# A change to a kernel

A Trainium2 kernel in Tile for eight cores. Each change is traced through the code before it is run; then its result is given, and at the end why.

## The inputs

From the reference program:

~~~python
kernel_name = 'mk_flamingo_gated_d1_seqx_r4_5069a5'
~~~

The reference program's inputs, by name, type and shape, before any split over the cores:

~~~text
x: bfloat16 [8, 512, 256]
ctx_1024: bfloat16 [8, 512, 256]
g_xattn: bfloat16 [1]
g_ffn: bfloat16 [1]
L0_xattn_Wq: bfloat16 [256, 256]
L0_xattn_Wkv: bfloat16 [32, 256]
L0_xattn_Wc: bfloat16 [256, 256]
L0_ffn_gate_w: bfloat16 [256, 8]
L0_ffn_w1: bfloat16 [8, 256, 1024]
L0_ffn_b1: bfloat16 [8, 1024]
L0_ffn_w2: bfloat16 [8, 1024, 256]
L0_ffn_b2: bfloat16 [8, 256]
~~~

## The kernel

This version passes the check below. Parts that the changes do not touch are left out, as marked.

~~~python
import contextlib
import concourse.bass as bass
import concourse.tile as tile
from concourse import mybir
from concourse.libnrt import PhysicalAddress
from concourse.replica_groups import get_dma_mask_from_physical, logical_to_physical_core_id
F32 = mybir.dt.float32
BF = mybir.dt.bfloat16
U32 = mybir.dt.uint32
AF = mybir.ActivationFunctionType
OP = mybir.AluOpType
AX = mybir.AxisListType
CAP = 96
EPS = 1e-5
BANKS = {"L": 3, "S": 2, "O": 2, "V": 1}
def input_shard_spec():
    b = ("core_a", "core_b", "hbm")
    return {"x": (b, None, None), "ctx_1024": (b, None, None)}
def kernel(tc, ins, outs):
    nc = tc.nc
    out = outs[0]
    V, A, G, T, S = nc.vector, nc.scalar, nc.gpsimd, nc.tensor, nc.sync
# ... lines 23 to 31 left out
    ):
        def sb(shape, dt, name, pool=act, **k):
            return pool.tile(shape, dt, name=name, **k)
        def pt(tag, shape, dt=F32, name=None):
            return ps.tile(shape, dt, name=name or ("p" + tag), tag=tag, bufs=BANKS[tag])
# ... lines 37 to 42 left out
        b1r = sb([64, 128], BF, "b1r")
        b2 = sb([8, 256], BF, "b2")
        gg = sb([128, 2], BF, "gg")
        tg = sb([128, 2], F32, "tg")
        tmp1 = sb([128, 1], F32, "tmp1")
        V.memset(tmp1[:], 0.0)
        cin = ins["ctx_1024"][0].rearrange("(p t) d -> p t d", t=4)
        S.dma_start(out=wq[:], in_=ins["L0_xattn_Wq"].rearrange("(k p) d -> p k d", p=128))
        A.dma_start(out=c_sb[:, 0:2, :], in_=cin[:, 0:2, :])
        S.dma_start(out=c_sb[:, 2:4, :], in_=cin[:, 2:4, :])
        A.dma_start(out=x_sb[:], in_=ins["x"][0].rearrange("(p t) d -> p t d", t=4))
        A.activation(tmp1[:], tmp1[:], AF.Exp)
        S.dma_start(out=wkv[:], in_=ins["L0_xattn_Wkv"][:, :])
        S.dma_start(out=wc[:], in_=ins["L0_xattn_Wc"].rearrange("(k p) d -> p k d", p=128))
        S.dma_start(out=gg[:, 0:1], in_=ins["g_xattn"][None, :].to_broadcast([128, 1]))
        S.dma_start(out=gg[:, 1:2], in_=ins["g_ffn"][None, :].to_broadcast([128, 1]))
        S.dma_start(out=gw[:], in_=ins["L0_ffn_gate_w"].rearrange("(k p) e -> p k e", p=128))
        S.dma_start(out=b1r[:], in_=ins["L0_ffn_b1"].rearrange("e (f p) -> (e f) p", p=128))
        S.dma_start(out=b2[:], in_=ins["L0_ffn_b2"][:, :])
# ... lines 62 to 70 left out
        ident = sb([128, 128], BF, "ident", cst)
        tri0 = sb([128, 128], BF, "tri0", cst)
        tri = sb([128, 128], BF, "tri", cst)
        onesb = sb([128, 128], BF, "onesb", cst)
# ... lines 75 to 78 left out
        G.affine_select(out=ident[:], in_=onesb[:], compare_op=OP.is_equal, fill=0.0, base=0,
                        pattern=[[-1, 128]], channel_multiplier=1)
        G.affine_select(out=tri0[:], in_=onesb[:], compare_op=OP.is_gt, fill=0.0, base=0,
                        pattern=[[1, 128]], channel_multiplier=-1)
        G.affine_select(out=tri[:], in_=tri0[:], compare_op=OP.not_equal, fill=-256.0, base=0,
                        pattern=[[-1, 128]], channel_multiplier=1)
        iota = sb([128, 256], BF, "iota", cst)
        G.iota(iota[:, 0:192], pattern=[[1, 192]], base=-256, channel_multiplier=0,
               allow_small_or_imprecise_dtypes=True)
        G.iota(iota[:, 192:256], pattern=[[1, 64]], base=-128, channel_multiplier=0,
               allow_small_or_imprecise_dtypes=True)
        iota8 = sb([128, 2, 2, 8], F32, "iota8", cst)
        G.iota(iota8[:], pattern=[[0, 4], [1, 8]], base=0, channel_multiplier=0,
               allow_small_or_imprecise_dtypes=True)
        hm = sb([128, 8], F32, "hm", cst)
        hmt = sb([128, 8], F32, "hmt", cst)
        G.affine_select(out=hmt[:], in_=onesf[:, 0:8], compare_op=OP.is_ge, fill=0.0, base=0,
                        pattern=[[-16, 8]], channel_multiplier=1)
        G.affine_select(out=hm[:], in_=hmt[:], compare_op=OP.is_ge, fill=0.0, base=15,
                        pattern=[[16, 8]], channel_multiplier=-1)
        nhalf = sb([128, 4], F32, "nhalf", cst)
        G.memset(nhalf[:], -0.5)
        v1 = sb([128, 34], BF, "v1")
        G.memset(v1[:], 0.0)
        idcs = []
        for hf in range(2):
            idc = sb([128, 272], BF, f"idc{hf}")
            G.tensor_copy(idc[:, 0:128], ident[:])
            G.tensor_copy(idc[:, 144:272], ident[:])
            idcs.append(idc)
        def rstd_of(mv, n, name):
            rs = sb([128, n], F32, name + "rs")
            ve = sb([128, n], F32, name + "ve")
            V.tensor_scalar(ve[:], mv[:, :, 1], EPS, None, op0=OP.add)
            G.tensor_tensor(rs[:], ve[:], nhalf[:, 0:n], op=OP.pow)
            return rs
        warm_ps = pt("V", [128, 512], name="warm")
        wsrc = sb([128, 512], BF, "wsrc", cst)
        V.memset(wsrc[:], 1.0)
        for i in range(6):
            T.matmul(warm_ps[:], lhsT=onesb[:], rhs=wsrc[:], start=True, stop=True)
        pid = nc.partition_id(engines=[mybir.EngineType.SP, mybir.EngineType.Pool])
        wqcs = [sb([128, 256], BF, f"wqc{k}") for k in range(2)]
        mvqs = [sb([128, 2], F32, f"mvq{k}") for k in range(2)]
        sts = [sb([128, 6], F32, "stq", wrk) for k in range(2)]
        for k in range(2):
            V.bn_stats(sts[k][:], wq[:, k, :])
        for k in range(2):
            V.bn_aggr(mvqs[k][:], sts[k][:])
        for k in range(2):
            V.tensor_scalar(wqcs[k][:], wq[:, k, :], mvqs[k][:, 0:1], None, op0=OP.subtract)
        def transposes(src, tag):
            ps2 = [pt(tag, [128, 512], BF, name="tr") for d in range(2)]
            for d in range(2):
                for t in range(4):
                    T.transpose(ps2[d][:, t * 128:(t + 1) * 128], src[:, t, d * 128:(d + 1) * 128], ident[:])
            return ps2
        cT_ps = transposes(c_sb, "S")
        w_ps = pt("L", [128, 2, 288], BF, name="wkvq")
        for d in range(2):
            T.transpose(w_ps[:, d, 256:288], wkv[:, d * 128:(d + 1) * 128], ident[0:32, 0:32])
        for k in range(2):
            for d in range(2):
                T.transpose(w_ps[:, d, k * 128:(k + 1) * 128], wq[:, k, d * 128:(d + 1) * 128], ident[:])
        xr_ps = transposes(x_sb, "L")
        cTs = [sb([128, 512], BF, f"cT{d}") for d in range(2)]
        A.copy(cTs[0][:], cT_ps[0][:])
        V.tensor_copy(cTs[1][:], cT_ps[1][:])
        wqT = sb([128, 2, 256], BF, "wqT")
        wkvT = sb([128, 2, 144], BF, "wkvT")
        A.copy(wqT[:], w_ps[:, :, 0:256])
        V.tensor_copy(wkvT[:, :, 0:128].rearrange("p k (r i) -> p k r i", r=8),
                      w_ps[:, :, None, 256:272].to_broadcast([128, 2, 8, 16]))
        V.tensor_copy(wkvT[:, :, 128:144], w_ps[:, :, 272:288])
        gks = [sb([128, 512], BF, f"gk{m}") for m in range(2)]
        xrs = [sb([128, 512], BF, f"xr{m}") for m in range(2)]
        g_ps = [pt("O", [128, 512]) for m in range(2)]
        mvs = [sb([128, 2, 2], F32, f"mv1_{hf}") for hf in range(2)]
        def stats1(t):
            st = sb([128, 6], F32, "st1", wrk)
            V.bn_stats(st[:], x_sb[:, t, :])
            V.bn_aggr(mvs[t // 2][:, t % 2, :], st[:])
        for m in range(2):
            for k in range(2):
                T.matmul(g_ps[m][:], lhsT=wqcs[k][:, m * 128:(m + 1) * 128], rhs=cTs[k][:], start=(k == 0), stop=(k == 1))
        A.copy(xrs[0][:], xr_ps[0][:])
        V.tensor_copy(xrs[1][:], xr_ps[1][:])
        A.copy(gks[0][:], g_ps[0][:])
        stats1(0)
        V.tensor_copy(gks[1][:], g_ps[1][:])
        rss = {}
        def rstd1(hf):
            rss[hf] = rstd_of(mvs[hf], 2, f"a{hf}")
        nmxs = [sb([128, 1], F32, f"nmx{t}") for t in range(4)]
        ssums = [sb([128, 3], F32, "ssum0"), sb([128, 1], F32, "ssum1")]
        sgns = [sb([128, 512], BF, f"sgn{t}") for t in range(4)]
        tiess = [sb([128, 3], F32, "ties0"), sb([128, 1], F32, "ties1")]
        rws = [sb([128, 3], BF, "rw0"), sb([128, 1], BF, "rw1")]
        scs = [pt("L", [128, 512], name="sc") for t in range(3)] + [pt("V", [128, 512], name="sc")]
        def score(t, k):
            T.matmul(scs[t][:], lhsT=xrs[k][:, t * 128:(t + 1) * 128], rhs=gks[k][:], start=(k == 0), stop=(k == 1))
        def sign(t):
            V.tensor_reduce(nmxs[t][:], scs[t][:], axis=AX.X, op=OP.max, negate=True)
            A.activation(sgns[t][:], scs[t][:], AF.Sign, bias=nmxs[t][:], accum_out=ssums[t // 3][:, t % 3:t % 3 + 1])
        def tie(c):
            V.tensor_scalar(tiess[c][:], ssums[c][:], 512.0, None, op0=OP.add)
            with nc.allow_low_precision("0/1 row weights"):
                V.reciprocal(rws[c][:], tiess[c][:])
        kp = sb([128, 4, 128], BF, "kp")
        vp = sb([128, 4, 16], F32, "vp")
        kv_pss = []
        def kvproj(jj):
            kv_ps = pt("S", [128, 2, 256])
            for j in range(2):
                jb = jj * 2 + j
                for k in range(2):
                    T.matmul(kv_ps[:, j, 0:144], lhsT=cTs[k][:, jb * 128:(jb + 1) * 128], rhs=wkvT[:, k, :],
                             start=(j == 0 and k == 0), stop=(j == 1 and k == 1), skip_group_check=True)
            kv_pss.append(kv_ps)
        xhs = [sb([128, 2, 256], BF, f"xh{hf}") for hf in range(2)]
        def normx(t):
            hf, c = divmod(t, 2)
            V.tensor_scalar(xhs[hf][:, c, :], x_sb[:, t, :], mvs[hf][:, c, 0:1], rss[hf][:, c:c + 1],
                            op0=OP.subtract, op1=OP.mult)
        xTs = [sb([128, 2, 256], BF, f"xT{hf}") for hf in range(2)]
        qTs = [sb([128, 2, 256], BF, f"qT{hf}") for hf in range(2)]
        xTp = {}
        def xtrans(hf):
            xTp[hf] = pt("S", [128, 2, 2, 128], BF)
            for t in range(2):
                for d in range(2):
                    T.transpose(xTp[hf][:, d, t, :], xhs[hf][:, t, d * 128:(d + 1) * 128], ident[:])
        def qproj(hf):
            q_ps = pt("S", [128, 2, 256])
            for m in range(2):
                for k in range(2):
                    T.matmul(q_ps[:, m, :], lhsT=wqT[:, k, m * 128:(m + 1) * 128], rhs=xTs[hf][:, k, :],
                             start=(m == 0 and k == 0), stop=(m == 1 and k == 1), skip_group_check=True)
            A.copy(qTs[hf][:], q_ps[:])
        wcT = sb([128, 2, 256], BF, "wcT")
        b1T = sb([128, 64], F32, "b1T")
        gwc = sb([128, 2, 8], BF, "gwc")
        htg = sb([128, 2], F32, "htg")
        score(0, 0)
        score(1, 0)
        kvproj(0)
        score(0, 1)
        score(1, 1)
        kvproj(1)
        score(2, 0)
        score(2, 1)
        score(3, 0)
        score(3, 1)
        stats1(1)
        rstd1(0)
        for jj in range(2):
            A.copy(kp[:, jj * 2:jj * 2 + 2, :], kv_pss[jj][:, :, 0:128])
            if jj == 0:
                sign(0)
        A.copy(vp[:, 0:2, :], kv_pss[0][:, :, 128:144])
        sign(1)
        A.copy(vp[:, 2:4, :], kv_pss[1][:, :, 128:144])
        sign(2)
        sign(3)
        normx(0)
        normx(1)
        tie(0)
        xtrans(0)
        V.tensor_copy(xTs[0][:], xTp[0][:].rearrange("p d t c -> p d (t c)"))
        tie(1)
        cn_ps = pt("L", [128, 4])
        def counts(t):
            rw = rws[t // 3][:, t % 3:t % 3 + 1]
            T.matmul(cn_ps[:], lhsT=onesb[:], rhs=rw.to_broadcast([128, 4]), start=(t == 0), stop=False,
                     skip_group_check=True)
            for j in range(4):
                T.matmul(cn_ps[:, j:j + 1], lhsT=sgns[t][:, j * 128:(j + 1) * 128], rhs=rw,
                         start=False, stop=(j == 3 and t == 3), skip_group_check=True)
        for t in range(3):
            counts(t)
        wcT_ps = pt("O", [128, 2, 256], BF)
        for k in range(2):
            for d in range(2):
                T.transpose(wcT_ps[:, d, k * 128:(k + 1) * 128], wc[:, k, d * 128:(d + 1) * 128], ident[:])
        counts(3)
        cnt = sb([128, 4], F32, "cnt")
        mskf = sb([128, 4], F32, "mskf")
        mskb = sb([128, 4], BF, "mskb")
        V.tensor_scalar(mskb[:], cn_ps[:], 1e-3, None, op0=OP.is_gt)
        A.activation(tg[:], gg[:], AF.Tanh)
        rk_ps = pt("L", [128, 4])
        T.matmul(rk_ps[:], lhsT=tri[:], rhs=mskb[:], start=True, stop=False, skip_group_check=True)
        for j in range(1, 4):
            T.matmul(rk_ps[:, j:4], lhsT=onesb[:], rhs=mskb[:, 0:4 - j], start=False, stop=(j == 3), skip_group_check=True)
        rk = sb([128, 4], F32, "rk")
        V.tensor_copy(rk[:], rk_ps[:])
        qproj(0)
        A.copy(cnt[:], cn_ps[:])
        G.tensor_copy(mskf[:], mskb[:])
        A.activation(wcT[:], wcT_ps[:], AF.Copy, scale=tg[:, 0:1])
        b1_ps = pt("O", [128, 64], BF)
        T.transpose(b1_ps[:], b1r[:], ident[0:64, 0:64])
        A.copy(b1T[:], b1_ps[:])
        Ps = [sb([128, 256], BF, f"P{j}") for j in range(4)]
        for j in range(4):
            V.tensor_scalar(Ps[j][:], iota[:], rk[:, j:j + 1], None, op0=OP.is_equal)
        kT_ps = pt("L", [128, 192])
        for j in range(4):
            T.matmul(kT_ps[:], lhsT=kp[:, j, :], rhs=Ps[j][:, 0:192], start=(j == 0), stop=(j == 3))
        kTb = sb([128, 320], BF, "kTb")
        ksts = [sb([128, 384], BF, f"kst{r}") for r in range(4)]
        def kmask(r):
            a, b = 2 * r, 2 * r + 1
            V.tensor_scalar(ksts[r][:, 0:192], kTb[:, 0:192], hm[:, a:a + 1], None, op0=OP.mult)
            V.tensor_scalar(ksts[r][:, 192:384], kTb[:, 128:320], hm[:, b:b + 1], None, op0=OP.mult)
        V.tensor_scalar(ksts[0][:, 0:192], kT_ps[:], hm[:, 0:1], None, op0=OP.mult)
        A.activation(ksts[0][:, 192:256], kT_ps[:, 128:192], AF.Copy, scale=hm[:, 1:2])
        A.activation(ksts[0][:, 256:384], kT_ps[:, 0:128], AF.Copy, scale=hm[:, 1:2])
        V.tensor_copy(kTb[:, 0:192], kT_ps[:])
        V.tensor_copy(kTb[:, 192:320], kTb[:, 0:128])
        for r in range(1, 4):
            kmask(r)
        vx = sb([128, 4, 17], BF, "vx")
        V.tensor_tensor(vx[:, :, 0:16], vp[:], cnt[:, :, None].to_broadcast([128, 4, 16]), op=OP.mult)
        V.tensor_copy(vx[:, :, 16], cnt[:])
        v0 = sb([128, 17], BF, "v0")
        def values():
            v_ps = pt("S", [128, 2, 17])
            for s in range(2):
                for j in range(4):
                    T.matmul(v_ps[:, s, :], lhsT=Ps[j][:, s * 128:(s + 1) * 128], rhs=vx[:, j, :],
                             start=(s == 0 and j == 0), stop=(s == 1 and j == 3), skip_group_check=True)
            V.tensor_copy(v0[:], v_ps[:, 0, :])
            V.tensor_copy(v1[0:64, 0:17], v_ps[0:64, 1, :])
            V.tensor_copy(v1[64:128, 17:34], v_ps[64:128, 1, :])
        def gates():
            gm_ps = pt("S", [128, 8])
            for k in range(2):
                T.matmul(gm_ps[:], lhsT=mean[:], rhs=gw[:, k, :], start=(k == 0), stop=(k == 1))
            V.tensor_tensor(gwc[:], gw[:], gm_ps[:, None, :].to_broadcast([128, 2, 8]), op=OP.subtract)
            V.tensor_scalar(htg[:, 0:1], tg[:, 1:2], 0.5, None, op0=OP.mult)
            V.tensor_scalar(htg[:, 1:2], tg[:, 1:2], -0.5, None, op0=OP.mult)
        o_bfs = [sb([128, 2, 2, 128], BF, f"o_bf{hf}") for hf in range(2)]
        oTs = [sb([128, 2, 2, 128], BF, f"oT{hf}") for hf in range(2)]
        opvs = {}
        exs = {}
        def qk(hf, m, g, i):
            q = qTs[hf][:, m, :]
            if i == 0:
                exs[hf, m, g] = sb([128, 6, 256], BF, "ex", wrk)
# ... lines 329 to 338 left out
            A.activation(ex[:, 2 * i:2 * i + 2, :], lg[:], AF.Exp, scale=0.25)
        def pv(hf, m, g):
            ex = exs[hf, m, g]
            if g == 0:
                opvs[hf, m] = pt("VO"[m], [128, 2, 8, 17], name="opv")
            opv = opvs[hf, m]
            for i in range(2):
                r = 2 * g + i
                for t in range(2):
                    tt = slice(t * 128, (t + 1) * 128)
                    dst = opv[:, t, 2 * r:2 * r + 2, :]
                    T.matmul(dst, lhsT=ex[:, 2 * i, tt], rhs=v1[:], start=(r == 0 and t == 0), stop=False,
                             skip_group_check=True)
                    T.matmul(dst[:, 0, :], lhsT=ex[:, 2 * i + 1, tt], rhs=v0[:], start=False, stop=False,
                             skip_group_check=True)
                    T.matmul(dst[:, 1, :], lhsT=ex[:, 4 + i, tt], rhs=v0[:], start=False, stop=(r == 3 and t == 1),
                             skip_group_check=True)
        def norm(hf, m):
            opv = opvs[hf, m]
            rec = sb([128, 2, 8], F32, "rec", wrk)
            V.reciprocal(rec[:], opv[:, :, :, 16])
            V.tensor_tensor(o_bfs[hf][:, m].rearrange("p t (h i) -> p t h i", h=8),
                            opv[:, :, :, 0:16], rec[:, :, :, None].to_broadcast([128, 2, 8, 16]), op=OP.mult)
        def otrans(hf, m):
            oT_ps = pt("S", [128, 2, 128], BF)
            for t in range(2):
                T.transpose(oT_ps[:, t, :], o_bfs[hf][:, m, t, :], ident[:])
            V.tensor_copy(oTs[hf][:, m], oT_ps[:])
        res = {}
        accs = {}
        def outproj(hf, d):
            if d == 0:
                accs[hf] = pt("O" if hf < 2 else "V", [128, 2, 256], name=f"acc{hf}")
                for t in range(2):
                    T.matmul(accs[hf][:, t, :], lhsT=ident[:], rhs=x_sb[:, hf % 2 * 2 + t, :], start=(t == 0), stop=False,
                             skip_group_check=True)
            for t in range(2):
                T.matmul(accs[hf][:, t, :], lhsT=oTs[hf][:, d, t, :], rhs=wcT[:, d, :], start=False, stop=False,
                         skip_group_check=True)
        R = {}
        def r_copy(hf):
            R[hf] = r = {}
            r["xw"] = xw = sb([128, 2, 256], BF, f"xw{hf}")
            V.tensor_copy(xw[:], accs[hf][:])
            r["mv"] = sb([128, 2, 2], F32, f"mv{hf}")
        def r_stats(hf, t):
            st = sb([128, 6], F32, "st2", wrk)
            V.bn_stats(st[:], accs[hf][:, t, :])
            V.bn_aggr(R[hf]["mv"][:, t, :], st[:])
        def r_trans(hf):
            r = R[hf]
            r["x2T_ps"] = x2T_ps = pt("S", [128, 2, 2, 128], BF)
            for t in range(2):
                for d in range(2):
                    T.transpose(x2T_ps[:, d, t, :], r["xw"][:, t, d * 128:(d + 1) * 128], ident[:])
        def r_evac(hf):
            r = R[hf]
            r["x2T"] = x2T = sb([128, 2, 2, 128], BF, f"x2T{hf}")
            V.tensor_copy(x2T[:], r["x2T_ps"][:])
        def r_rstd(hf):
            r = R[hf]
            r["rs"] = rstd_of(r["mv"], 2, f"b{hf}")
        def r_gate(hf):
            r = R[hf]
            gl_ps = pt("S", [128, 2, 8])
            for t in range(2):
                for d in range(2):
                    T.matmul(gl_ps[:, t, :], lhsT=r["x2T"][:, d, t, :], rhs=gwc[:, d, :], start=(t == 0 and d == 0),
                             stop=(t == 1 and d == 1), skip_group_check=True)
            gl = sb([128, 2, 8], F32, f"gl{hf}")
            V.tensor_copy(gl[:], gl_ps[:])
            mxs = [sb([128, 8], F32, f"mx{hf}{t}") for t in range(2)]
            ix = sb([128, 2, 8], U32, f"ix{hf}")
            for t in range(2):
                V.max(mxs[t][:], gl[:, t, :])
            for t in range(2):
                V.max_index(ix[:, t, :], mxs[t][:], gl[:, t, :])
            r["eq"] = eq = sb([128, 2, 2, 8], BF, f"eq{hf}")
            V.tensor_tensor(eq[:], iota8[:], ix[:, :, 0:2, None].to_broadcast([128, 2, 2, 8]), op=OP.is_equal)
            r["Mb"] = Mb = sb([128, 2, 8], BF, f"Mb{hf}")
            V.tensor_tensor(Mb[:], eq[:, :, 0], eq[:, :, 1], op=OP.add)
            df = sb([128, 2], F32, f"df{hf}")
            for t in range(2):
                V.tensor_scalar(df[:, t:t + 1], mxs[t][:, 0:1], mxs[t][:, 1:2], r["rs"][:, t:t + 1],
                                op0=OP.subtract, op1=OP.mult)
            r["df"] = df
        def r_x2(hf):
            r = R[hf]
            r["x2"] = x2 = sb([128, 2, 256], BF, f"x2{hf}")
            for t in range(2):
                V.tensor_scalar(x2[:, t, :], r["xw"][:, t, :], r["mv"][:, t, 0:1], r["rs"][:, t:t + 1],
                                op0=OP.subtract, op1=OP.mult)
        def r_pos(hf):
            r = R[hf]
            pos_ps = pt("S", [128, 2, 8])
            T.matmul(pos_ps[:], lhsT=tri[:], rhs=r["Mb"][:], start=True, stop=False, skip_group_check=True)
            T.matmul(pos_ps[:, 1, :], lhsT=onesb[:], rhs=r["Mb"][:, 0, :], start=False, stop=True, skip_group_check=True)
            pos = sb([128, 2, 8], F32, f"pos{hf}")
            V.tensor_copy(pos[:], pos_ps[:])
            res[hf] = (accs[hf], r["x2"], pos)
        def r_tanh(hf):
            r = R[hf]
            r["th"] = th = sb([128, 2], F32, f"th{hf}")
            A.activation(th[:], r["df"][:], AF.Tanh, scale=0.5)
        def r_weights(hf):
            r = R[hf]
            wt = sb([128, 2, 2], F32, f"wt{hf}")
            V.tensor_scalar(wt[:, :, 0], r["th"][:], htg[:, 0:1], htg[:, 0:1], op0=OP.mult, op1=OP.add)
            V.tensor_scalar(wt[:, :, 1], r["th"][:], htg[:, 1:2], htg[:, 0:1], op0=OP.mult, op1=OP.add)
            cw = sb([128, 2, 2, 8], F32, f"cw{hf}")
            V.tensor_tensor(cw[:], r["eq"][:], wt[:, :, :, None].to_broadcast([128, 2, 2, 8]), op=OP.mult)
            cb = idcs[hf][:, 128:144].rearrange("p (t e) -> p t e", t=2)
            V.tensor_tensor(cb, cw[:, :, 0], cw[:, :, 1], op=OP.add)
        def r_bias1(hf):
            cT2_ps = pt("S", [8, 2, 128], BF)
            for t in range(2):
                T.transpose(cT2_ps[:, t, :], idcs[hf][:, 128 + 8 * t:136 + 8 * t], ident[:])
            R[hf]["cT2"] = cT2 = sb([8, 2, 128], BF, f"cT2{hf}")
            V.tensor_copy(cT2[:], cT2_ps[:])
        def r_bias2(hf):
            for t in range(2):
                T.matmul(accs[hf][:, t, :], lhsT=R[hf]["cT2"][:, t, :], rhs=b2[:], start=False, stop=False,
                         skip_group_check=True)
        xes, hs, pws, ys, wss = {}, {}, {}, {}, {}
        Pes = {}
        def onehot(i):
            hf, e = divmod(i, 8)
            pos = res[hf][2]
            Pes[i] = sb([128, 2, CAP], BF, "Pe", wrk)
            for t in range(2):
                V.tensor_scalar(Pes[i][:, t, :], iota[:, 0:CAP], pos[:, t, e:e + 1], None, op0=OP.is_equal)
        def dispatch(i):
            hf, e = divmod(i, 8)
            x2 = res[hf][1]
            xe_ps = pt("S", [128, 2, CAP])
            for d in range(2):
                for t in range(2):
                    T.matmul(xe_ps[:, d, :], lhsT=x2[:, t, d * 128:(d + 1) * 128], rhs=Pes[i][:, t, :],
                             start=(d == 0 and t == 0), stop=(d == 1 and t == 1), skip_group_check=True)
            xe = sb([128, 2, CAP], BF, "xe", wrk)
            V.tensor_copy(xe[:], xe_ps[:])
            xes[i] = xe
        def up(i, g):
            e = i % 8
            if g == 0:
                hs[i] = sb([128, 8, CAP], BF, "h", wrk)
            h = hs[i]
            h_ps = pt("L", [128, 4, CAP])
            for f4 in range(4):
                f = g * 4 + f4
                for k in range(2):
                    T.matmul(h_ps[:, f4, :], lhsT=w1s[e][:, k, f * 128:(f + 1) * 128], rhs=xes[i][:, k, :],
                             start=(f4 == 0 and k == 0), stop=(f4 == 3 and k == 1), skip_group_check=True)
            for f4 in range(4):
                f = g * 4 + f4
                A.activation(h[:, f, :], h_ps[:, f4, :], AF.Gelu, bias=b1T[:, e * 8 + f:e * 8 + f + 1])
        def slots(i):
            hf, e = divmod(i, 8)
            idc = idcs[hf]
            pT_ps = pt("S", [CAP, 264])
            T.matmul(pT_ps[:, 0:136], lhsT=Pes[i][:, 0, :], rhs=idc[:, 0:136], start=True, stop=False, skip_group_check=True)
            T.matmul(pT_ps[:, 128:264], lhsT=Pes[i][:, 1, :], rhs=idc[:, 136:272], start=False, stop=True, skip_group_check=True)
            pw = sb([CAP, 264], BF, "pw", wrk)
            ws = sb([CAP, 1], F32, "ws", wrk)
            V.tensor_copy(pw[:], pT_ps[:])
            V.tensor_copy(ws[:], pT_ps[:, 128 + e:129 + e])
            pws[i], wss[i] = pw, ws
        def down(i):
            e = i % 8
            y_ps = pt("V", [CAP, 256])
            for f in range(8):
                T.matmul(y_ps[:], lhsT=hs[i][:, f, :], rhs=w2s[e][:, f, :], start=(f == 0), stop=(f == 7))
            y = sb([CAP, 256], BF, "y", wrk)
            V.tensor_scalar(y[:], y_ps[:], wss[i][:, 0:1], None, op0=OP.mult)
            ys[i] = y
        def combine(i):
            hf, e = divmod(i, 8)
            acc = res[hf][0]
            for t in range(2):
                T.matmul(acc[:, t, :], lhsT=pws[i][:, t * 136:t * 136 + 128], rhs=ys[i][:], start=False,
                         stop=(e == 7 and t == 1), skip_group_check=True)
        everys = [sb([128, 8, 256], BF, f"every{t}") for t in range(4)]
        out4 = out.rearrange("b (p t) d -> p b t d", t=4)
        def finish_half(hf, source):
            mines = [sb([128, 256], BF, "mine", min4) for t in range(2)]
            for t in range(2):
                V.tensor_copy(mines[t][:], source[:, t, :])
            for arm in tc.SwitchCoreId([mybir.EngineType.Pool]):
                rank = arm.logical % 8
                base = arm.logical - rank
                root = logical_to_physical_core_id(base, arm.node_id_4)
                pa = PhysicalAddress.from_phys(root, node_id=arm.node_id_4)
                masks = [get_dma_mask_from_physical(logical_to_physical_core_id(base + r, arm.node_id_4), root)
                         for r in range(8)]
                total = sum(bin(m).count("1") for m in masks)
                for t in range(2):
                    cc.remote_dma(everys[2 * hf + t][:, rank], mines[t][:], remote_sem=cc.sems[2 * hf + t], pid=pa.pnc,
                                  routing_id=pa.rid, dma_engine_mask=masks[rank])
            with tc.If(pid == 0):
                for t in (2 * hf, 2 * hf + 1):
                    cc.wait_inc(cc.sems[t], total, acquire=[everys[t][:]])
                    S.dma_start(out=out4[:, :, t, :], in_=everys[t][:])
        totals = []
        bd = sb([128, 128], BF, "bd", cst)
        thr = sb([128, 11], F32, "thr", cst)
        vios = sb([128, 2, 11], BF, "vios")
        bad = sb([1, 1], mybir.dt.int32, "bad")
        kmax = sb([128, 1], F32, "kmax")
        qms = [sb([128, 2], F32, f"qm{hf}") for hf in range(2)]
        bprs = [sb([128, 2], BF, f"bpr{hf}") for hf in range(2)]
        def check_consts():
            G.tensor_copy(bd[:].rearrange("p (h i) -> p h i", h=8), hm[:, :, None].to_broadcast([128, 8, 16]))
            G.memset(thr[:, 0:2], 240.0)
            G.memset(thr[:, 2:10], CAP + 0.5)
            G.memset(thr[:, 10:11], 192.5)
        def check_bound(hf):
            if hf == 0:
                V.tensor_reduce(kmax[:], kTb[:, 0:192], axis=AX.X, op=OP.max, apply_absolute_value=True)
            V.tensor_reduce(qms[hf][:], qTs[hf][:], axis=AX.X, op=OP.max, apply_absolute_value=True)
            V.tensor_scalar(bprs[hf][:], qms[hf][:], kmax[:, 0:1], None, op0=OP.mult)
        def check_half(hf):
            c_ps = pt("S", [128, 11])
            T.matmul(c_ps[:, 0:2], lhsT=bd[:], rhs=bprs[hf][:], start=True, stop=False, skip_group_check=True)
            for t in range(2):
                T.matmul(c_ps[:, 2:10], lhsT=onesb[:], rhs=R[hf]["Mb"][:, t, :], start=False, stop=False, skip_group_check=True)
            for j in range(4):
                T.matmul(c_ps[:, 10:11], lhsT=onesb[:], rhs=mskb[:, j:j + 1], start=False, stop=(j == 3), skip_group_check=True)
            V.tensor_tensor(vios[:, hf, :], c_ps[:], thr[:], op=OP.is_gt)
        def check_all():
            v_ps = pt("S", [1, 22])
            T.matmul(v_ps[:], lhsT=onesb[:, 0:1], rhs=vios[:], start=True, stop=True)
            badf = sb([1, 1], F32, "badf")
            V.tensor_reduce(badf[:], v_ps[:], axis=AX.X, op=OP.max)
            V.tensor_scalar(bad[:], badf[:], 1.0, None, op0=OP.min)
        def long_way():
            kT_ps = pt("L", [128, 512])
            for k in range(2):
                T.matmul(kT_ps[:], lhsT=wkvT[:, k, 0:128], rhs=cTs[k][:], start=(k == 0), stop=(k == 1))
            k8 = sb([128, 512], BF, "k8")
            V.tensor_copy(k8[:], kT_ps[:])
            nm_ps = pt("L", [128, 512])
            for j in range(4):
                mb = sb([128, 128], BF, "mb", lng)
                V.tensor_scalar(mb[:], onesb[:], mskf[:, j:j + 1], None, op0=OP.mult)
                T.matmul(nm_ps[:, j * 128:(j + 1) * 128], lhsT=mb[:], rhs=ident[:], start=(j == 0), stop=(j == 3),
                         skip_group_check=True)
            negm = sb([128, 512], F32, "negm")
            V.tensor_scalar(negm[:], nm_ps[:], 1.0, 1e30, op0=OP.subtract, op1=OP.mult)
            for hf in range(2):
                o_bfs.append(sb([128, 2, 2, 128], BF, f"o_long{hf}"))
                oTs.append(sb([128, 2, 2, 128], BF, f"oT_long{hf}"))
                idcs.append(sb([128, 272], BF, f"idc_long{hf}"))
            for h in range(8):
                kh = sb([128, 512], BF, "kh", lng)
                V.tensor_scalar(kh[:], k8[:], hm[:, h:h + 1], None, op0=OP.mult)
                for hf in range(2):
                    for m in range(2):
                        for t in range(2):
                            lg = pt("L", [128, 512])
                            T.matmul(lg[:], lhsT=qTs[hf][:, m, t * 128:(t + 1) * 128], rhs=kh[:], start=True, stop=True)
                            lm = sb([128, 512], F32, "lm", lng)
                            V.tensor_tensor(lm[:], lg[:], negm[:], op=OP.add)
                            nmx = sb([128, 1], F32, "lnmx", lng)
                            V.tensor_reduce(nmx[:], lm[:], axis=AX.X, op=OP.max, negate=True)
                            nm4 = sb([128, 1], F32, "lnm4", lng)
                            V.tensor_scalar(nm4[:], nmx[:], 0.25, None, op0=OP.mult)
                            p = sb([128, 512], BF, "lp", lng)
                            A.activation(p[:], lm[:], AF.Exp, scale=0.25, bias=nm4[:])
                            pT_ps = pt("S", [128, 4, 128], BF)
                            for j in range(4):
                                T.transpose(pT_ps[:, j, :], p[:, j * 128:(j + 1) * 128], ident[:])
                            pT = sb([128, 4, 128], BF, "lpT", lng)
                            V.tensor_copy(pT[:], pT_ps[:])
# ... lines 612 to 614 left out
                            rec = sb([128, 1], F32, "lrec", lng)
                            V.reciprocal(rec[:], po[:, 16:17])
                            V.tensor_scalar(o_bfs[2 + hf][:, m, t, h * 16:(h + 1) * 16], po[:, 0:16], rec[:, 0:1], None,
                                            op0=OP.mult)
            for hf in (2, 3):
                for m in range(2):
# ... lines 621 to 623 left out
                r_copy(hf)
                for t in range(2):
                    r_stats(hf, t)
                r_trans(hf)
                r_evac(hf)
                r_rstd(hf)
                r_gate(hf)
                r_x2(hf)
                r_tanh(hf)
                r_weights(hf)
                r_bias1(hf)
                r_bias2(hf)
                x2, x2T = R[hf]["x2"], sb([128, 2, 2, 128], BF, f"x2n{hf}")
                x2T_ps = pt("S", [128, 2, 2, 128], BF)
                for t in range(2):
                    for d in range(2):
                        T.transpose(x2T_ps[:, d, t, :], x2[:, t, d * 128:(d + 1) * 128], ident[:])
                V.tensor_copy(x2T[:], x2T_ps[:])
                cf = sb([128, 2, 8], F32, f"cf{hf}")
                V.tensor_copy(cf[:], idcs[hf][:, 128:144].rearrange("p (t e) -> p t e", t=2))
                total = sb([128, 2, 256], F32, f"tot{hf}")
                V.tensor_copy(total[:], accs[hf][:])
                for e in range(8):
                    h = sb([128, 8, 256], BF, "lh", lng)
                    for f in range(8):
                        h_ps = pt("L", [128, 256])
                        for k in range(2):
                            T.matmul(h_ps[:], lhsT=w1s[e][:, k, f * 128:(f + 1) * 128], rhs=x2T[:, k],
                                     start=(k == 0), stop=(k == 1))
                        A.activation(h[:, f, :], h_ps[:], AF.Gelu, bias=b1T[:, e * 8 + f:e * 8 + f + 1])
                    for t in range(2):
                        y_ps = pt("L", [128, 256])
# ... lines 656 to 658 left out
                        V.scalar_tensor_tensor(total[:, t, :], y_ps[:], cf[:, t, e:e + 1], total[:, t, :],
                                               op0=OP.mult, op1=OP.add)
                totals.append(total)
        lgs = iter([(hf, m, g, i) for hf in range(2) for m in range(2) for g in range(2) for i in range(3)])
        def nx(n=1):
            for _ in range(n):
                qk(*next(lgs))
        stack = contextlib.ExitStack()
        cc = stack.enter_context(tc.collective(replica_groups=[list(range(8))], shared_outs=[ev[:] for ev in everys], sems=4))
        nx(3)
        values()
        nx(2)
        stats1(2)
        stats1(3)
        rstd1(1)
        pv(0, 0, 0)
        nx(3)
        pv(0, 0, 1)
        normx(2)
        normx(3)
        norm(0, 0)
        nx(2)
        xtrans(1)
        V.tensor_copy(xTs[1][:], xTp[1][:].rearrange("p d t c -> p d (t c)"))
        nx(1)
        pv(0, 1, 0)
        otrans(0, 0)
        nx(1)
        qproj(1)
        outproj(0, 0)
        gates()
        check_consts()
        check_bound(0)
        nx(2)
        pv(0, 1, 1)
        norm(0, 1)
        nx(3)
        otrans(0, 1)
        nx(1)
        pv(1, 0, 0)
        outproj(0, 1)
        r_copy(0)
        nx(3)
        pv(1, 0, 1)
        r_trans(0)
        r_stats(0, 0)
        r_stats(0, 1)
        r_evac(0)
        r_rstd(0)
        nx(2)
        r_gate(0)
        nx(1)
        pv(1, 1, 0)
        r_x2(0)
        r_pos(0)
        onehot(0)
        r_tanh(0)
        A.activation(tmp1[:], tmp1[:], AF.Gelu)
        dispatch(0)
        onehot(1)
        norm(1, 0)
        pv(1, 1, 1)
        up(0, 0)
        dispatch(1)
        up(0, 1)
        norm(1, 1)
        r_weights(0)
        otrans(1, 0)
        otrans(1, 1)
        onehot(2)
        slots(0)
        up(1, 0)
        r_bias1(0)
        outproj(1, 0)
        outproj(1, 1)
        r_copy(1)
        up(1, 1)
        r_bias2(0)
        dispatch(2)
        slots(1)
        r_stats(1, 0)
        down(0)
        onehot(3)
        r_trans(1)
        check_bound(1)
        check_half(0)
        rest = {2: (lambda: r_stats(1, 1), lambda: (r_rstd(1), r_evac(1))),
                3: (lambda: r_gate(1), lambda: r_x2(1)),
                4: (lambda: (r_tanh(1), check_half(1)), lambda: (r_pos(1), check_all())),
                5: (lambda: r_weights(1), lambda: onehot(8)),
                6: (lambda: r_bias1(1), lambda: onehot(9)),
                7: (lambda: r_bias2(1), lambda: None)}
        def items(a, b):
            for i in range(a, b):
                if i < 16:
                    up(i, 0)
                combine(i - 2)
                if i - 2 == 7:
                    finish_half(0, accs[0])
                if i < 16:
                    up(i, 1)
                if i in rest:
                    rest[i][0]()
                if i < 15:
                    dispatch(i + 1)
                if i < 16:
                    slots(i)
                if i <= 16:
                    down(i - 1)
                if i in rest:
                    rest[i][1]()
                if i < 14 and (i + 2) % 8 not in (0, 1):
                    onehot(i + 2)
        items(2, 8)
# ... lines 773 to 784 left out
~~~

## The check

Each version is built for the chip and then run in the instruction-level simulator with its race detector on. The run must end, and the outputs must be finite and agree with the reference within bounds. A version can fail by a data race, a semaphore race, a deadlock, NaN or inf, wrong values, a read of memory that it has not written, or a refusal by the build. The simulator fills memory that was never written with NaN and refuses most reads of bytes that still belong to an earlier tile. Tile gives a tile its slot at its first write; tiles of one tag take their slots in the order in which the code first writes them, while other ready work may be reordered; a deadlock over slots is found when the kernel is built. The race detector takes semaphore waits and drains, with what follows from them, as order. Queue order serves between TensorE's matmuls and transposes, except in the row-tile case below; on another engine it does not order a compute instruction's write after an earlier compute instruction's read, whatever the distance. It also counts as data races, when nothing orders them, two engines on one PSUM bank and 32-partition quadrant, reads included; two matmuls from different row tiles of one tiling mode into one bank and quadrant; and two Pool instructions in which different Q7 cores both read or both write the same 16 partitions, the cores being counted from each operand's start partition. A wait on an engine's compute instruction covers its earlier compute instructions. Most reads of SBUF or PSUM bytes last written under another tensor's name are refused, padding included.

## Change 1, to the kernel above

~~~diff
--- before.py
+++ after.py
@@ -112,11 +112,11 @@
             V.tensor_scalar(ve[:], mv[:, :, 1], EPS, None, op0=OP.add)
             G.tensor_tensor(rs[:], ve[:], nhalf[:, 0:n], op=OP.pow)
             return rs
-        warm_ps = pt("V", [128, 512], name="warm")
-        wsrc = sb([128, 512], BF, "wsrc", cst)
-        V.memset(wsrc[:], 1.0)
-        for i in range(6):
-            T.matmul(warm_ps[:], lhsT=onesb[:], rhs=wsrc[:], start=True, stop=True)
+        def warm(tag, n):
+            ps1 = pt(tag, [128, 512], name="warm")
+            for i in range(n):
+                T.matmul(ps1[:], lhsT=onesb[:], rhs=onesb[:, None, :].to_broadcast([128, 4, 128]), start=True, stop=True)
+        warm("V", 6)
         pid = nc.partition_id(engines=[mybir.EngineType.SP, mybir.EngineType.Pool])
         wqcs = [sb([128, 256], BF, f"wqc{k}") for k in range(2)]
         mvqs = [sb([128, 2], F32, f"mvq{k}") for k in range(2)]
@@ -142,14 +142,8 @@
                 T.transpose(w_ps[:, d, k * 128:(k + 1) * 128], wq[:, k, d * 128:(d + 1) * 128], ident[:])
         xr_ps = transposes(x_sb, "L")
         cTs = [sb([128, 512], BF, f"cT{d}") for d in range(2)]
-        A.copy(cTs[0][:], cT_ps[0][:])
-        V.tensor_copy(cTs[1][:], cT_ps[1][:])
         wqT = sb([128, 2, 256], BF, "wqT")
         wkvT = sb([128, 2, 144], BF, "wkvT")
-        A.copy(wqT[:], w_ps[:, :, 0:256])
-        V.tensor_copy(wkvT[:, :, 0:128].rearrange("p k (r i) -> p k r i", r=8),
-                      w_ps[:, :, None, 256:272].to_broadcast([128, 2, 8, 16]))
-        V.tensor_copy(wkvT[:, :, 128:144], w_ps[:, :, 272:288])
         gks = [sb([128, 512], BF, f"gk{m}") for m in range(2)]
         xrs = [sb([128, 512], BF, f"xr{m}") for m in range(2)]
         g_ps = [pt("O", [128, 512]) for m in range(2)]
@@ -158,17 +152,25 @@
             st = sb([128, 6], F32, "st1", wrk)
             V.bn_stats(st[:], x_sb[:, t, :])
             V.bn_aggr(mvs[t // 2][:, t % 2, :], st[:])
+        A.copy(cTs[0][:], cT_ps[0][:])
+        V.tensor_copy(cTs[1][:], cT_ps[1][:])
         for m in range(2):
             for k in range(2):
                 T.matmul(g_ps[m][:], lhsT=wqcs[k][:, m * 128:(m + 1) * 128], rhs=cTs[k][:], start=(k == 0), stop=(k == 1))
         A.copy(xrs[0][:], xr_ps[0][:])
+        stats1(0)
         V.tensor_copy(xrs[1][:], xr_ps[1][:])
+        stats1(1)
         A.copy(gks[0][:], g_ps[0][:])
-        stats1(0)
         V.tensor_copy(gks[1][:], g_ps[1][:])
+        A.copy(wkvT[:, :, 0:128].rearrange("p k (r i) -> p k r i", r=8),
+               w_ps[:, :, None, 256:272].to_broadcast([128, 2, 8, 16]))
+        A.copy(wkvT[:, :, 128:144], w_ps[:, :, 272:288])
+        A.copy(wqT[:], w_ps[:, :, 0:256])
         rss = {}
         def rstd1(hf):
             rss[hf] = rstd_of(mvs[hf], 2, f"a{hf}")
+        rstd1(0)
         nmxs = [sb([128, 1], F32, f"nmx{t}") for t in range(4)]
         ssums = [sb([128, 3], F32, "ssum0"), sb([128, 1], F32, "ssum1")]
         sgns = [sb([128, 512], BF, f"sgn{t}") for t in range(4)]
@@ -178,12 +180,16 @@
         def score(t, k):
             T.matmul(scs[t][:], lhsT=xrs[k][:, t * 128:(t + 1) * 128], rhs=gks[k][:], start=(k == 0), stop=(k == 1))
         def sign(t):
-            V.tensor_reduce(nmxs[t][:], scs[t][:], axis=AX.X, op=OP.max, negate=True)
+            V.tensor_reduce(nmxs[t][:], scs[t][:], axis=AX.X, op=OP.max, negate=(t < 3))
+            if t == 3:
+                V.tensor_scalar(sgns[t][:], scs[t][:], nmxs[t][:], 0.0, op0=OP.is_equal, op1=OP.add, accum_out=ssums[1][:])
+                return
             A.activation(sgns[t][:], scs[t][:], AF.Sign, bias=nmxs[t][:], accum_out=ssums[t // 3][:, t % 3:t % 3 + 1])
         def tie(c):
-            V.tensor_scalar(tiess[c][:], ssums[c][:], 512.0, None, op0=OP.add)
+            if c == 0:
+                V.tensor_scalar(tiess[c][:], ssums[c][:], 512.0, None, op0=OP.add)
             with nc.allow_low_precision("0/1 row weights"):
-                V.reciprocal(rws[c][:], tiess[c][:])
+                V.reciprocal(rws[c][:], (tiess if c == 0 else ssums)[c][:])
         kp = sb([128, 4, 128], BF, "kp")
         vp = sb([128, 4, 16], F32, "vp")
         kv_pss = []
@@ -214,58 +220,56 @@
                 for k in range(2):
                     T.matmul(q_ps[:, m, :], lhsT=wqT[:, k, m * 128:(m + 1) * 128], rhs=xTs[hf][:, k, :],
                              start=(m == 0 and k == 0), stop=(m == 1 and k == 1), skip_group_check=True)
-            A.copy(qTs[hf][:], q_ps[:])
+            if hf == 0:
+                A.copy(qTs[hf][:], q_ps[:])
+            else:
+                V.tensor_copy(qTs[hf][:], q_ps[:])
         wcT = sb([128, 2, 256], BF, "wcT")
         b1T = sb([128, 64], F32, "b1T")
         gwc = sb([128, 2, 8], BF, "gwc")
         htg = sb([128, 2], F32, "htg")
-        score(0, 0)
-        score(1, 0)
-        kvproj(0)
-        score(0, 1)
-        score(1, 1)
-        kvproj(1)
-        score(2, 0)
-        score(2, 1)
-        score(3, 0)
-        score(3, 1)
-        stats1(1)
-        rstd1(0)
+        for t in range(4):
+            for k in range(2):
+                score(t, k)
+            if t == 1:
+                kvproj(0)
+                kvproj(1)
         for jj in range(2):
             A.copy(kp[:, jj * 2:jj * 2 + 2, :], kv_pss[jj][:, :, 0:128])
-            if jj == 0:
-                sign(0)
-        A.copy(vp[:, 0:2, :], kv_pss[0][:, :, 128:144])
-        sign(1)
-        A.copy(vp[:, 2:4, :], kv_pss[1][:, :, 128:144])
-        sign(2)
-        sign(3)
-        normx(0)
-        normx(1)
-        tie(0)
-        xtrans(0)
-        V.tensor_copy(xTs[0][:], xTp[0][:].rearrange("p d t c -> p d (t c)"))
-        tie(1)
-        cn_ps = pt("L", [128, 4])
-        def counts(t):
-            rw = rws[t // 3][:, t % 3:t % 3 + 1]
-            T.matmul(cn_ps[:], lhsT=onesb[:], rhs=rw.to_broadcast([128, 4]), start=(t == 0), stop=False,
-                     skip_group_check=True)
-            for j in range(4):
-                T.matmul(cn_ps[:, j:j + 1], lhsT=sgns[t][:, j * 128:(j + 1) * 128], rhs=rw,
-                         start=False, stop=(j == 3 and t == 3), skip_group_check=True)
-        for t in range(3):
-            counts(t)
+            A.copy(vp[:, jj * 2:jj * 2 + 2, :], kv_pss[jj][:, :, 128:144])
         wcT_ps = pt("O", [128, 2, 256], BF)
         for k in range(2):
             for d in range(2):
                 T.transpose(wcT_ps[:, d, k * 128:(k + 1) * 128], wc[:, k, d * 128:(d + 1) * 128], ident[:])
-        counts(3)
+        b1_ps = pt("O", [128, 64], BF)
+        T.transpose(b1_ps[:], b1r[:], ident[0:64, 0:64])
+        warm("S", 7)
+        for t in range(4):
+            sign(t)
+        A.activation(tg[:], gg[:], AF.Tanh)
+        A.activation(wcT[:], wcT_ps[:], AF.Copy, scale=tg[:, 0:1])
+        A.copy(b1T[:], b1_ps[:])
+        tie(1)
+        tie(0)
+        normx(0)
+        normx(1)
+        cn_ps = pt("L", [128, 4])
+        def counts(t):
+            rw = rws[t // 3][:, t % 3:t % 3 + 1]
+            if t < 3:
+                T.matmul(cn_ps[:], lhsT=onesb[:], rhs=rw.to_broadcast([128, 4]), start=(t == 0), stop=False,
+                         skip_group_check=True)
+            for j in range(4):
+                T.matmul(cn_ps[:, j:j + 1], lhsT=sgns[t][:, j * 128:(j + 1) * 128], rhs=rw,
+                         start=False, stop=(j == 3 and t == 3), skip_group_check=True)
+        for t in range(4):
+            counts(t)
+        xtrans(0)
         cnt = sb([128, 4], F32, "cnt")
         mskf = sb([128, 4], F32, "mskf")
         mskb = sb([128, 4], BF, "mskb")
         V.tensor_scalar(mskb[:], cn_ps[:], 1e-3, None, op0=OP.is_gt)
-        A.activation(tg[:], gg[:], AF.Tanh)
+        V.tensor_copy(xTs[0][:], xTp[0][:].rearrange("p d t c -> p d (t c)"))
         rk_ps = pt("L", [128, 4])
         T.matmul(rk_ps[:], lhsT=tri[:], rhs=mskb[:], start=True, stop=False, skip_group_check=True)
         for j in range(1, 4):
@@ -273,12 +277,9 @@
         rk = sb([128, 4], F32, "rk")
         V.tensor_copy(rk[:], rk_ps[:])
         qproj(0)
+        warm("V", 1)
         A.copy(cnt[:], cn_ps[:])
         G.tensor_copy(mskf[:], mskb[:])
-        A.activation(wcT[:], wcT_ps[:], AF.Copy, scale=tg[:, 0:1])
-        b1_ps = pt("O", [128, 64], BF)
-        T.transpose(b1_ps[:], b1r[:], ident[0:64, 0:64])
-        A.copy(b1T[:], b1_ps[:])
         Ps = [sb([128, 256], BF, f"P{j}") for j in range(4)]
         for j in range(4):
             V.tensor_scalar(Ps[j][:], iota[:], rk[:, j:j + 1], None, op0=OP.is_equal)
@@ -291,13 +292,14 @@
             a, b = 2 * r, 2 * r + 1
             V.tensor_scalar(ksts[r][:, 0:192], kTb[:, 0:192], hm[:, a:a + 1], None, op0=OP.mult)
             V.tensor_scalar(ksts[r][:, 192:384], kTb[:, 128:320], hm[:, b:b + 1], None, op0=OP.mult)
-        V.tensor_scalar(ksts[0][:, 0:192], kT_ps[:], hm[:, 0:1], None, op0=OP.mult)
-        A.activation(ksts[0][:, 192:256], kT_ps[:, 128:192], AF.Copy, scale=hm[:, 1:2])
-        A.activation(ksts[0][:, 256:384], kT_ps[:, 0:128], AF.Copy, scale=hm[:, 1:2])
         V.tensor_copy(kTb[:, 0:192], kT_ps[:])
+        A.activation(ksts[0][:, 192:256], kTb[:, 128:192], AF.Copy, scale=hm[:, 1:2])
+        V.tensor_scalar(ksts[0][:, 0:192], kTb[:, 0:192], hm[:, 0:1], None, op0=OP.mult)
         V.tensor_copy(kTb[:, 192:320], kTb[:, 0:128])
-        for r in range(1, 4):
-            kmask(r)
+        kmask(1)
+        V.tensor_scalar(ksts[0][:, 256:384], kTb[:, 0:128], hm[:, 1:2], None, op0=OP.mult)
+        kmask(2)
+        kmask(3)
         vx = sb([128, 4, 17], BF, "vx")
         V.tensor_tensor(vx[:, :, 0:16], vp[:], cnt[:, :, None].to_broadcast([128, 4, 16]), op=OP.mult)
         V.tensor_copy(vx[:, :, 16], cnt[:])
@@ -400,6 +402,29 @@
             r["rs"] = rstd_of(r["mv"], 2, f"b{hf}")
         def r_gate(hf):
             r = R[hf]
+            r["gl"] = gl_ps = pt("S", [128, 2, 8])
+            for t in range(2):
+                for d in range(2):
+                    T.matmul(gl_ps[:, t, :], lhsT=r["x2T"][:, d, t, :], rhs=gwc[:, d, :], start=(t == 0 and d == 0),
+                             stop=(t == 1 and d == 1), skip_group_check=True)
+            mx = sb([128, 2, 8], F32, f"mx{hf}")
+            for t in range(2):
+                V.max(mx[:, t, :], gl_ps[:, t, :])
+            r["Mb"] = Mb = sb([128, 2, 8], BF, f"Mb{hf}")
+            V.tensor_tensor(Mb[:], gl_ps[:], mx[:, :, 1:2].to_broadcast([128, 2, 8]), op=OP.is_ge)
+            r["eq"] = eq = sb([128, 2, 2, 8], BF, f"eq{hf}")
+            V.tensor_tensor(eq[:, :, 0], gl_ps[:], mx[:, :, 0:1].to_broadcast([128, 2, 8]), op=OP.is_ge)
+            r["mx"] = mx
+        def r_df(hf):
+            r = R[hf]
+            mx, eq = r["mx"], r["eq"]
+            df0 = sb([128, 2], F32, f"df0{hf}")
+            r["df"] = df = sb([128, 2], F32, f"df{hf}")
+            V.tensor_tensor(df0[:], mx[:, :, 0], mx[:, :, 1], op=OP.subtract)
+            V.tensor_tensor(eq[:, :, 1], r["Mb"][:], eq[:, :, 0], op=OP.subtract)
+            V.tensor_tensor(df[:], df0[:], r["rs"][:], op=OP.mult)
+        def r_gate_exact(hf):
+            r = R[hf]
             gl_ps = pt("S", [128, 2, 8])
             for t in range(2):
                 for d in range(2):
@@ -540,8 +565,8 @@
                     S.dma_start(out=out4[:, :, t, :], in_=everys[t][:])
         totals = []
         bd = sb([128, 128], BF, "bd", cst)
-        thr = sb([128, 11], F32, "thr", cst)
-        vios = sb([128, 2, 11], BF, "vios")
+        thr = sb([128, 12], F32, "thr", cst)
+        vios = sb([128, 2, 12], BF, "vios")
         bad = sb([1, 1], mybir.dt.int32, "bad")
         kmax = sb([128, 1], F32, "kmax")
         qms = [sb([128, 2], F32, f"qm{hf}") for hf in range(2)]
@@ -551,21 +576,26 @@
             G.memset(thr[:, 0:2], 240.0)
             G.memset(thr[:, 2:10], CAP + 0.5)
             G.memset(thr[:, 10:11], 192.5)
+            G.memset(thr[:, 11:12], 512.5)
         def check_bound(hf):
             if hf == 0:
                 V.tensor_reduce(kmax[:], kTb[:, 0:192], axis=AX.X, op=OP.max, apply_absolute_value=True)
             V.tensor_reduce(qms[hf][:], qTs[hf][:], axis=AX.X, op=OP.max, apply_absolute_value=True)
             V.tensor_scalar(bprs[hf][:], qms[hf][:], kmax[:, 0:1], None, op0=OP.mult)
         def check_half(hf):
-            c_ps = pt("S", [128, 11])
+            c_ps = pt("S", [128, 12])
             T.matmul(c_ps[:, 0:2], lhsT=bd[:], rhs=bprs[hf][:], start=True, stop=False, skip_group_check=True)
             for t in range(2):
                 T.matmul(c_ps[:, 2:10], lhsT=onesb[:], rhs=R[hf]["Mb"][:, t, :], start=False, stop=False, skip_group_check=True)
             for j in range(4):
-                T.matmul(c_ps[:, 10:11], lhsT=onesb[:], rhs=mskb[:, j:j + 1], start=False, stop=(j == 3), skip_group_check=True)
+                T.matmul(c_ps[:, 10:11], lhsT=onesb[:], rhs=mskb[:, j:j + 1], start=False, stop=False, skip_group_check=True)
+            for t in range(2):
+                for e in range(8):
+                    T.matmul(c_ps[:, 11:12], lhsT=onesb[:], rhs=R[hf]["Mb"][:, t, e:e + 1], start=False,
+                             stop=(t == 1 and e == 7), skip_group_check=True)
             V.tensor_tensor(vios[:, hf, :], c_ps[:], thr[:], op=OP.is_gt)
         def check_all():
-            v_ps = pt("S", [1, 22])
+            v_ps = pt("S", [1, 24])
             T.matmul(v_ps[:], lhsT=onesb[:, 0:1], rhs=vios[:], start=True, stop=True)
             badf = sb([1, 1], F32, "badf")
             V.tensor_reduce(badf[:], v_ps[:], axis=AX.X, op=OP.max)
@@ -627,7 +657,7 @@
                 r_trans(hf)
                 r_evac(hf)
                 r_rstd(hf)
-                r_gate(hf)
+                r_gate_exact(hf)
                 r_x2(hf)
                 r_tanh(hf)
                 r_weights(hf)
@@ -672,28 +702,29 @@
         stats1(3)
         rstd1(1)
         pv(0, 0, 0)
-        nx(3)
-        pv(0, 0, 1)
+        nx(2)
         normx(2)
         normx(3)
+        nx(1)
+        xtrans(1)
+        V.tensor_copy(xTs[1][:], xTp[1][:].rearrange("p d t c -> p d (t c)"))
+        pv(0, 0, 1)
+        nx(1)
+        qproj(1)
         norm(0, 0)
         nx(2)
-        xtrans(1)
-        V.tensor_copy(xTs[1][:], xTp[1][:].rearrange("p d t c -> p d (t c)"))
-        nx(1)
         pv(0, 1, 0)
         otrans(0, 0)
         nx(1)
-        qproj(1)
         outproj(0, 0)
         gates()
         check_consts()
-        check_bound(0)
         nx(2)
         pv(0, 1, 1)
         norm(0, 1)
         nx(3)
         otrans(0, 1)
+        check_bound(0)
         nx(1)
         pv(1, 0, 0)
         outproj(0, 1)
@@ -709,15 +740,17 @@
         r_gate(0)
         nx(1)
         pv(1, 1, 0)
+        A.activation(tmp1[:], tmp1[:], AF.Gelu)
+        r_df(0)
         r_x2(0)
         r_pos(0)
         onehot(0)
         r_tanh(0)
-        A.activation(tmp1[:], tmp1[:], AF.Gelu)
+        pv(1, 1, 1)
+        warm("L", 2)
         dispatch(0)
         onehot(1)
         norm(1, 0)
-        pv(1, 1, 1)
         up(0, 0)
         dispatch(1)
         up(0, 1)
@@ -743,7 +776,7 @@
         check_bound(1)
         check_half(0)
         rest = {2: (lambda: r_stats(1, 1), lambda: (r_rstd(1), r_evac(1))),
-                3: (lambda: r_gate(1), lambda: r_x2(1)),
+                3: (lambda: r_gate(1), lambda: (r_df(1), r_x2(1))),
                 4: (lambda: (r_tanh(1), check_half(1)), lambda: (r_pos(1), check_all())),
                 5: (lambda: r_weights(1), lambda: onehot(8)),
                 6: (lambda: r_bias1(1), lambda: onehot(9)),
@@ -752,11 +785,11 @@
             for i in range(a, b):
                 if i < 16:
                     up(i, 0)
+                if i < 16:
+                    up(i, 1)
                 combine(i - 2)
                 if i - 2 == 7:
                     finish_half(0, accs[0])
-                if i < 16:
-                    up(i, 1)
                 if i in rest:
                     rest[i][0]()
                 if i < 15:
~~~

### Trace

1. The hunks in order:
   - `warm(tag, n)` replaces the warm-up and drops `wsrc`; it takes PSUM tags V, S and L.
   - The `cTs`, `wqT` and `wkvT` copies move, and `wkvT` goes to ScalarE. `stats1(1)` and `rstd1(0)` move up.
   - `sign(3)` becomes `is_equal` with `accum_out`; `tie` changes to match.
   - `qproj(1)` evacuates on VectorE.
   - The score, kv, `wcT_ps`, `b1_ps`, counts and `xtrans(0)` order changes.
   - `ksts[0]` is built from `kTb`.
   - `r_gate` is split into `r_gate`, `r_df` and `r_gate_exact`.
   - `thr`, `vios` and `c_ps` gain a column, and `v_ps` gains two.
   - The order of `xtrans(1)`, `qproj(1)`, `check_bound(0)` and `pv(1,1,1)` changes; `up(i, 1)` moves before `combine(i - 2)`.

2. Warm-up operand: `onesb[:, None, :].to_broadcast([128, 4, 128])` gives 512 columns for a [128,512] fp32 output, 2048 bytes, one bank. Is a 3-D moving operand against a 2-D output legal? The old `T.matmul(v_ps[:], ..., rhs=vios[:])` pairs [1,22] with [128,2,11], so free sizes are matched flat. `onesb` was already the stationary operand there and is written in the left-out constants. No printed line still names `wsrc`.

3. Tag L at the start: `w_ps`, `xr_ps[0]` and `xr_ps[1]` fill three slots. `scs[0..2]` need all three back. The readers of `w_ps` are now three ScalarE copies, and those of `xr_ps` are the `xrs` copies; all stand before `score(0, 0)` and wait only on earlier TensorE work. Can ScalarE stall behind a later matmul? Its queue is `cTs[0]`, `xrs[0]`, `gks[0]`, `wkvT`, `wqT`; `gks[0]` needs `g_ps`, which needs `cTs` and `wqcs`, both earlier. No cycle.

4. Tag S: `cT_ps` takes two, then `kv_pss[0]` and `kv_pss[1]` after the `cTs` copies, then `warm("S", 7)`, `xTp[0]`, `q_ps`. The warm tile needs one kv bank back; `kp` and `vp` for jj=0 come earlier on ScalarE and need nothing from the warm-up. `xTp[0]` needs another, freed by jj=1 copies or the reader-less warm tile. It closes.

5. Tag V: warm, `scs[3]`, warm, `opvs[0,0]`. The second warm waits for `sign(3)`, which `counts(3)` needs anyway. Tag O: `g_ps` twice, `wcT_ps`, `b1_ps`, `opvs[0,1]`, `accs[0]`, `opvs[1,1]`, `accs[1]`. `wcT` and `b1T` copies free their banks before `pv(0, 1, 0)`; `norm(0, 1)` precedes `pv(1, 1, 0)`; `norm(1, 1)` precedes `outproj(1, 0)`. Nothing waits on itself.

6. ScalarE broadcast copy: `w_ps[:, :, None, 256:272]` gives [128,2,8,16], partition plus three free dims, which fits the 4-D operand layout in the Trainium skill's SBUF page. The PSUM page allows ScalarE reads of any dtype. `kvproj` reads `wkvT` columns 0:144, and both copies cover 0:128 and 128:144.

7. `sign(3)`: `nmxs[3]` is the plain maximum (`negate=(t < 3)` is False), so `is_equal` gives 1 at ties and 0 elsewhere. The row sum is the tie count. Old: Sign gives 0 or -1, sum + 512 = ties. Equivalent; `tie(1)` takes the reciprocal of `ssums[1]`. Is the [128,1] `accum_out` of the right shape? `ssums[1]` is [128,1] F32. `tiess[1]` is never written and never read, so it claims no slot. The PSUM page names `tensor_scalar` with an accumulator output, so the form exists.

8. `counts`: for t=0 the ones matmul has start and sets bits on all four columns; sign matmuls then add. For t=3 the ones matmul is skipped, matching a 0/1 indicator: columns get +rw at the maximum. The last stop is t=3, j=3. Totals equal the old ones.

9. `rstd1(0)` follows `stats1(0)` and `stats1(1)`, which fill both entries of `mvs[0]`; `normx(0)` and `normx(1)` come later. `rss` is created on the line before `rstd1`.

10. `ksts[0]`: columns 0:192 take `kTb[0:192]`×hm0, 192:256 take `kTb[128:192]`×hm1, 256:384 take `kTb[0:128]`×hm1. `kmask` reads `kTb[128:320]`, that is 128:192 then the copy of 0:128, so the layout agrees. Does ScalarE's read of `kTb[128:192]` cross the write of 192:320? The bytes are disjoint, and Tile orders any overlap. `hm` is 0 or 1, so rounding first changes nothing.

11. New `r_gate`: `V.max` reads 8 PSUM values per t. Each `tensor_tensor` has one PSUM input and one SBUF input, within the PSUM page's limit of one. `Mb` is gl ≥ second maximum, `eq[:, :, 0]` is gl ≥ first. `r_df` writes `eq[:, :, 1] = Mb - eq0`, before `r_weights`. `r["rs"]` exists: `r_rstd(0)` is earlier, and `r_rstd(1)` is in `rest[2]` against `r_df(1)` in `rest[3]`. `df` precedes `r_tanh` (i=4). Names `df00`, `df01`, `mx0`, `mx1` collide with no printed name.

12. Gate ties: a tied row would mark more than two experts. Column 11 sums `Mb` over 128×2 rows: 512 when clean, against `thr` 512.5, so a tie raises `bad`. The `c_ps` group opens once on 0:2; column 11 meets clear bits, overwrites first, then adds 15 times. All 12 columns are written before `vios`, and `v_ps` has 24. `long_way` (partly left out) calls `r_gate_exact`, which still sets `df`, `eq` and `Mb`.

13. The `nx` counts: 3+2+2+1+1+2+1+2+3+1+3+2+1 = 24, the iterator's length. `pv(0,0,1)` needs items 3 to 5 and stands after 8; `pv(0,1,0)` needs 6 to 8, after 11. The first hf=1 item is index 12, after `qproj(1)` at 9. Two `ex` groups await their `pv` at 8 and at 11, as before.

14. Late moves: `check_bound(0)` still precedes `check_half(0)`. `warm("L", 2)` needs an L bank freed by an earlier Exp. With `up(i, 1)` before `combine(i - 2)`, `h` is first written by `up(i, 0)` as before, and the `pw` and `y` order against `combine` is kept. SBUF falls by `wsrc`'s 1 KiB and gains only small tiles.

15. No fault appears. The riskiest new access is the VectorE `accum_out` in `sign(3)`, closed by `nmxs[3]` holding the unnegated maximum and `counts(3)` skipping the ones matmul. The slot orders of steps 3 to 5 close as well. The forecast is that the version passes.

Verdict before the run: it passes the check (chance of passing: 83 in 100).

### Result

The version passed the check.

## Why change 1 passed

A near version read memory that it had not written, or went out of bounds:

~~~text
concourse.bass_interp.WorkerFailure: Worker process crashed during simulation: 1 (exit code 1), 2 (exit code 1), 3 (exit code 1), 4 (exit code 1), 5 (exit code 1), 6 (exit code 1), 7 (exit code 1), 8 (exit code 1)
Worker 1 raised RuntimeError: Attempt to read data for sbuf tensor cT0_256 (id: 53) accessed memory that's uninitialized
(The other workers' errors are in this exception's `raised`, and on stderr.)
~~~

From that version to this one:

~~~diff
--- before.py
+++ after.py
@@ -153,9 +153,9 @@
             V.bn_stats(st[:], x_sb[:, t, :])
             V.bn_aggr(mvs[t // 2][:, t % 2, :], st[:])
+        A.copy(cTs[0][:], cT_ps[0][:])
+        V.tensor_copy(cTs[1][:], cT_ps[1][:])
         for m in range(2):
             for k in range(2):
                 T.matmul(g_ps[m][:], lhsT=wqcs[k][:, m * 128:(m + 1) * 128], rhs=cTs[k][:], start=(k == 0), stop=(k == 1))
-        A.copy(cTs[0][:], cT_ps[0][:])
-        V.tensor_copy(cTs[1][:], cT_ps[1][:])
         A.copy(xrs[0][:], xr_ps[0][:])
         stats1(0)
~~~

The place that could most easily have broken is the move of the `cTs` evacuation. Change 1 takes `A.copy(cTs[0][:], cT_ps[0][:])` and `V.tensor_copy(cTs[1][:], cT_ps[1][:])` from just after the `cTs` tiles are made and puts them back after `stats1` is defined. They still stand ahead of the loop `T.matmul(g_ps[m][:], lhsT=wqcs[k][:, ...], rhs=cTs[k][:], ...)`.

Tile derives a read-after-write dependency from the order in which the code issues the accesses. With the copy first, the matmul is made to wait for it.

In the near version the same two copies stand below the loop. The first `g_ps` matmul then has no earlier writer of `cTs[0]` to wait for, and the later copy is only a write after a read. The message names this tensor: `cT0_256` "accessed memory that's uninitialized". Its reader is likely that matmul with k=0, as the message names no instruction. `kvproj`, the next printed reader, follows the copies in both versions.

The deciding rule, that a writer must be issued before its reader, comes from the code and the message. What a chip would read there is not run; nothing in the near code orders the copy before the matmul, so it would take whatever bytes lay in that SBUF.

The trace in hindsight. The forecast was right. Step 3 comes nearest to what decided it: "`gks[0]` needs `g_ps`, which needs `cTs` and `wqcs`, both earlier", with `cTs[0]` first in its ScalarE list. It used the order to exclude a cycle, and did not ask whether each moved copy still precedes its first reader.

Step 14 says SBUF "gains only small tiles"; recounted, the new `mx`, `df0` and threshold columns are small, so this holds. The 24 `nx` items and the 16 matmuls onto column 11, one overwrite and 15 additions, also recount correctly. Step 12 overstates the tie: where only the two largest gates are equal, both maxima are the same, `Mb` marks exactly two experts, and column 11 stays at 512 without raising `bad`. That is harmless, as `df` is then 0 and both experts get the weight `htg[:, 0:1]`; only a tie that reaches the third gate marks more than two. 

The pass settles the flat matching of `onesb[:, None, :].to_broadcast([128, 4, 128])`, the `accum_out` form in `sign(3)`, and the slot orders of steps 3 to 5. Step 2 rested on left-out lines for the write of `onesb`.

To carry over. When a change moves a PSUM evacuation copy past other code, find the first reader of the copied tile and check that the copy is still issued before it, since Tile makes a read wait only for writes already issued.
